# A change to a kernel

A Trainium2 kernel in raw Bass. Each change is traced through the code before it is run; then its result is given, and at the end why.

## The inputs

The reference program's inputs, by name, type and shape:

~~~text
L0_attn_x: float32 [16, 256, 128]
L0_attn_Wq: float32 [128, 128]
L0_attn_Wk: float32 [128, 128]
L0_attn_Wv: float32 [128, 128]
L0_attn_Wbeta: float32 [128, 4]
L0_attn_Wo: float32 [128, 128]
L0_attn_g_norm: float32 [32]
L0_ffn_W_r: float32 [128, 128]
L0_ffn_W_k: float32 [128, 128]
L0_ffn_W_v: float32 [128, 128]
L0_ffn_mu_r: float32 [128]
L0_ffn_mu_k: float32 [128]
L1_attn_Wq: float32 [8, 16, 128, 64]
L1_attn_bq: float32 [8, 16, 64]
L1_attn_Wk: float32 [8, 16, 128, 64]
L1_attn_bk: float32 [8, 16, 64]
L1_attn_Wv: float32 [8, 16, 128, 64]
L1_attn_bv: float32 [8, 16, 64]
L1_attn_Wo: float32 [8, 1024, 128]
L1_attn_bo: float32 [8, 128]
L1_attn_ln1_s: float32 [8, 128]
L1_attn_ln1_b: float32 [8, 128]
L1_attn_W1: float32 [8, 128, 512]
L1_attn_b1: float32 [8, 512]
L1_attn_W2: float32 [8, 512, 128]
L1_attn_b2: float32 [8, 128]
L1_attn_ln2_s: float32 [8, 128]
L1_attn_ln2_b: float32 [8, 128]
L1_ffn_weight: float32 [128, 128]
L1_ffn_ln_gamma: float32 [128]
L1_ffn_ln_beta: float32 [128]
L2_attn_Wq: float32 [128, 128]
L2_attn_bq: float32 [128]
L2_attn_Wk: float32 [128, 128]
L2_attn_bk: float32 [128]
L2_attn_Wv: float32 [128, 128]
L2_attn_bv: float32 [128]
L2_ffn_wi_w: float32 [512, 128]
L2_ffn_wo_w: float32 [128, 512]
L2_ffn_lora_As: float32 [8, 16, 128]
L2_ffn_lora_Bs: float32 [8, 512, 16]
L2_ffn_top_k_indices: int32 [2]
L2_ffn_top_k_values: float32 [2]
L3_attn_Wq: float32 [128, 128]
L3_attn_bq: float32 [128]
L3_attn_Wk: float32 [128, 128]
L3_attn_bk: float32 [128]
L3_attn_Wv: float32 [128, 128]
L3_attn_bv: float32 [128]
L3_attn_Wpos: float32 [128, 128]
L3_attn_Wout: float32 [128, 128]
L3_attn_bout: float32 [128]
L3_attn_u_bias: float32 [16, 8]
L3_attn_v_bias: float32 [16, 8]
L3_attn_ln_gamma: float32 [128]
L3_attn_ln_beta: float32 [128]
L3_ffn_w_gate: float32 [352, 128]
L3_ffn_w_up: float32 [352, 128]
L3_ffn_w_down: float32 [128, 352]
~~~

## The kernel

This version passes the check below. Parts that the changes do not touch are left out, as marked.

~~~python
import math
from contextlib import ExitStack
import concourse.bass as bass
import numpy as np
from concourse import mybir
F32 = mybir.dt.float32
I32 = mybir.dt.int32
BF16 = mybir.dt.bfloat16
ALU = mybir.AluOpType
ACT = mybir.ActivationFunctionType
AX = mybir.AxisListType
P = 128
B, T, D = 16, 256, 128
# ... lines 14 to 16 left out
NQ = GT // T
TQ = T // P
# ... lines 19 to 61 left out
    def __init__(self, sem, per=1, credit=0, base=0):
        self.sem, self.per, self.credit, self.base = sem, per, credit, base
    def wait(self, eng, t, k=None):
        eng.wait_ge(self.sem, t * self.per + ((self.per if k is None else k) + self.credit + self.base))
# ... lines 66 to 71 left out
class Step:
    def __init__(self, ev, at):
        self.sem, self.ev, self.at = ev.sem, ev, at
    def wait(self, eng, t, b=None):
        self.ev.wait(eng, t, self.at[(b or len(self.at)) - 1])
# ... lines 77 to 119 left out
def macaron(nc, A, out, stages=STAGES):
    ctx = ExitStack()
    with ctx:
# ... lines 123 to 128 left out
        def ev(name, per=1, credit=0, by=None, after=None):
            old = evs.get(after)
            if old:
                e = Ev(old.sem, per, credit, old.ended(G * stages.count(after_stage[after[:2]])) - credit)
            else:
                e = Ev(sem(name), per, credit)
                if credit:
                    grants.append((by, e))
            evs[name] = e
            return e
        arena = sb("arena", [P, ARENA])
        taken = {}
        def stage_memory(stage):
            def scratch(name, shape):
                size = math.prod(shape[1:])
                at = taken.get(stage, 0)
                taken[stage] = at + size
                assert taken[stage] <= ARENA, (stage, name, taken[stage])
                a = arena[0:shape[0], at:at + size]
# ... lines 148 to 262 left out
        packed_dram = nc.dram_tensor("packed_dram", (NQ, 2, 3, P, T), BF16, kind="Internal").ap()
# ... lines 264 to 872 left out
        if "attn0" in used:
# ... lines 874 to 941 left out
            at = order.index(("i21", 0))
            order[at:at + 2] = [("i21", 0), ("it5", 0), ("i21", 1), ("it5", 1)]
# ... lines 944 to 949 left out
            a0_ocopied = ev("a0_ocopied")
            a0_out = ev("a0_out")
# ... lines 952 to 956 left out
        def attn0(n, rep):
# ... lines 958 to 961 left out
            SYS = QT * H0 * P // DK0
            HEAD_ROWS = range(DK0 - 2, DK0 - 5, -1)
            def blk(k):
                return slice(k * DK0, (k + 1) * DK0)
            def of_seq(b):
                return slice(b * TQ * H0, (b + 1) * TQ * H0)
# ... lines 968 to 1039 left out
            def heads_act(i, done):
                def fn(g):
# ... lines 1042 to 1051 left out
                    last.then_inc(done.sem, 1)
                return fn
            def gram_pe(g):
                a0_zq.wait(nc.tensor, g)
                for j in range(QT):
# ... lines 1057 to 1062 left out
                    at = slice(j * P, (j + 1) * P)
                    nc.tensor.matmul(four(bank[:, 3 - j % 2, :]), a0_T[:, g % 3, 1, at], a0_Z[:, :, at],
                                     start=True, stop=True).then_inc(a0_gram.sem, 1)
            def agram_pe(g):
                a0_zk.wait(nc.tensor, g)
                for j in range(QT):
# ... lines 1069 to 1072 left out
                    at = slice(j * P, (j + 1) * P)
                    nc.tensor.matmul(four(bank[:, 3 - j % 2, :]), a0_T[:, g % 3, 1, at], a0_Z[:, :, at],
# ... lines 1075 to 1127 left out
            def ship_sync(sp):
                half = lambda i: slice(i * SYS, (i + 1) * SYS)
                for g in range(G + 1):
# ... lines 1131 to 1135 left out
                    if g >= 1:
                        v = inverse_dram[(g - 1) % 2]
                        a0_sub.wait(sp, g - 1)
                        for i in range(2):
                            sp.dma_start(v.rearrange("(s i e) -> i s e", i=2, e=DK0 * DK0 // 2)[i],
                                         a0_Xs[half(i), :]).then_inc(a0_xsent, 16)
                    if g < G:
                        for i in range(2):
                            sp.dma_start(a0_As[half(i), :], d.rearrange("(s e) -> s e", s=SYS)).then_inc(a0_loaded, 16)
                    if g >= 1:
# ... lines 1146 to 1149 left out
                        for k, at in ((0, 0), (2, 1)):
                            sp.dma_start(a0_I02[k * DK0:(k + 1) * DK0, :, at * DK0:(at + 1) * DK0],
# ... lines 1152 to 1278 left out
            def err_act(b, c):
                def fn(g):
                    a0_p["e1" if c else "err"].wait(nc.scalar, g, b + 1)
                    if g >= 1 and not c:
                        a0_out.wait(nc.scalar, g - 1)
# ... lines 1284 to 1370 left out
            def out_act(g):
                a0_oturned.wait(nc.scalar, g)
                a0_p["o"].wait(nc.scalar, g)
                nc.scalar.activation(a0_oT[:], bank[:, g % 2, :], ACT.Copy).then_inc(a0_ocopied.sem, 1)
            def out_pe(g):
                a0_ocopied.wait(nc.tensor, g)
# ... lines 1377 to 1380 left out
                last.then_inc(a0_out.sem, 1)
            def add_dve(g):
                a0_out.wait(nc.vector, g)
# ... lines 1384 to 1547 left out
        def attn1(n, rep):
# ... lines 1549 to 1558 left out
            def weights_sync(sp):
                def one_layer(layer):
# ... lines 1561 to 1563 left out
                    for half, done in enumerate((a1_half0, a1_half1)):
                        if not first:
                            a1_proj.wait(sp, layer * G - 1, NP1 // 2 * (half + 1))
                        for k in "kqv":
                            src = one(f"W{k}").rearrange("l h d k -> d (l h) k")[:, 8 * half:8 * half + 8, :]
                            sp.dma_start(w1p[k][:, half * H:(half + 1) * H].rearrange("p (h k) -> p h k", h=8), src)\
                                .then_inc(done, 16)
# ... lines 1571 to 1969 left out
                    apart(e)
                def bias_h2(layer):
                    if not isinstance(layer, int):
                        a1_zt.wait(e, layer * G - 1)
                        apart(e)
                    nc.scalar.activation(bd1[:, 3:6], per_d(3, 3, layer), ACT.Copy).then_inc(a1_bias_h2, 1)
                    e.wait_ge(a1_bias_h2, layer + 1)
                    apart(e)
                over_layers(e, NL1, lambda layer: steps(layer)[1], [bias_qkv, bias_y, bias_h, bias_h2],
                            lambda: nc.scalar.preload_act_table_set("natural_log_exp_and_others"))
            def program_dve(e):
                for step in (stats_dve, apply_dve):
                    for g in range(2):
                        step(g, g)
                def bias_qv(layer):
                    if not isinstance(layer, int):
                        a1_read["q"].wait(e, layer * G - 1)
                        a1_read["v"].wait(e, layer * G - 1)
                    nc.vector.tensor_copy(bq1[:], cols_qk[:, bass.ds((NL1 + layer) * NB1, NB1)])
                    nc.vector.tensor_copy(bv1[:], cols_v1[:, bass.ds(layer * NB1, NB1)]).then_inc(a1_bias_own, 1)
                    e.wait_ge(a1_bias_own, layer + 1)
                over_layers(e, NL1, lambda layer: steps(layer)[2], [bias_qv])
                over_groups(e, [(0, fin_dve)])
            def program_pool(e):
                for g in range(2):
                    rstd_pool(g, g)
                over_layers(e, NL1, lambda layer: steps(layer)[3], NO_HOOKS)
                a1_zt.wait(e, NL1 * G - 1)
                over_groups(e, [(0, fin_pool)])
            programs["sync"].append(weights_sync)
            programs["tensor"].append(program_pe)
            programs["scalar"].append(program_act)
            programs["vector"].append(program_dve)
            programs["gpsimd"].append(program_pool)
        H3, DH3, ST, NS3 = 16, 8, 32, 4
        SPLITS = 3
        KP3 = SPLITS * SPLITS * DH3
        KA3 = KP3 + SPLITS
        if "attn3" in used:
            scratch = stage_memory("attn3")
            def half_scratch(name, shape):
                return scratch(name, shape[:-1] + [shape[-1] // 2]).bitcast(BF16)
            by_channel = lambda a: a.rearrange("(h d) c -> d h c", d=DH3)
            w3 = {k: load(f"w3{k}", [P, P], A[f"L3_attn_W{k}"]) for k in ("v", "out")}
            w3.update((k, load(f"w3{k}", [P, P], by_channel(A[f"L3_attn_W{k}"]))) for k in ("q", "k", "pos"))
            gb3 = sb("gb3", [P, 2])
            loads.append((gb3[:, 0:1], A["L3_attn_ln_gamma"].rearrange("(c o) -> c o", o=1)))
            loads.append((gb3[:, 1:2], A["L3_attn_ln_beta"].rearrange("(c o) -> c o", o=1)))
            rows3 = sb("rows3", [1, TQ, P])
            for j in range(TQ):
                loads.append((rows3[:, j, :], A["L3_attn_bout"].rearrange("(a d) -> a d", a=1)))
            bcol3 = sb("bcol3", [P, 5])
            for i, b in enumerate(("bq", "bk")):
                loads.append((bcol3[:, i:i + 1], by_channel(A[f"L3_attn_{b}"].rearrange("(c o) -> c o", o=1))))
            for i, b in enumerate(("u_bias", "v_bias")):
                loads.append((bcol3[:, 2 + i:3 + i], A[f"L3_attn_{b}"].rearrange("h (k o) -> k h o", o=1)))
            loads.append((bcol3[:, 4:5], A["L3_attn_bv"].rearrange("(c o) -> c o", o=1)))
            SC3 = DH3 ** -0.5
            b3 = sb("b3", [P, 2])
            a3_shift = sb("a3_shift", [P, H3])
            shift_row = sb("shift_row", [H3, D])
            shift_rest = sb("shift_rest", [H3, D])
            shift_split = sb("shift_split", [H3, 2, SPLITS, D], BF16)
            wqT3, wkT3, wvT3, woT3 = (sb(f"w3{k}T", [P, P]) for k in ("q", "k", "v", "out"))
            turns += [(w3["q"][:], [(wqT3[:], None)]), (w3["k"][:], [(wkT3[:], SC3)]),
                      (w3["v"][:], [(wvT3[:], None)]), (w3["out"][:], [(woT3[:], None)])]
            pos_split = sb("pos_split", [P, 2, SPLITS, D], BF16)
            pos_rest = sb("pos_rest", [P, D])
            a3_pos = sb("a3_pos", [KA3, 2, H3, D], BF16)
            a3_qkp = half_scratch("a3_qkp", [P, NQ, 2, H3, T])
            a3_v = scratch("a3_v", [P, NQ, TQ, H3, ST])
            a3_m = scratch("a3_m", [P, 2, 2 * T])
            a3_R = scratch("a3_R", [P, 4, T])
            a3_p = scratch("a3_p", [P, 4, TQ, T])
            a3_pT = scratch("a3_pT", [P, 8, TQ, T])
            a3_ng = scratch("a3_ng", [P, 4, TQ])
            a3_cT = scratch("a3_cT", [P, NQ, NS3, T])
            a3_inv = scratch("a3_inv", [P, TQ, H3])
            a3_cn = scratch("a3_cn", [P, TQ, D])
            a3_cnT = scratch("a3_cnT", [P, T])
# ... lines 2050 to 2056 stand in the diff
            a3_turned_shift = sem("a3_turned_shift")
            a3_shift_made = sem("a3_shift_made")
            a3_pos_kept = sem("a3_pos_kept")
            a3_pos_loaded = sem("a3_pos_loaded")
            a3_cleared = sem("a3_cleared")
            a3_qk_psum = ev("a3_qk_psum", per=NQ, after="a0_ss")
            a3_v_psum = ev("a3_v_psum", per=NQ, after="a0_rnd")
            a3_x1 = ev("a3_x1", per=2 * NQ, after="a0_proj")
            a3_r1 = ev("a3_r1", per=2 * NQ, after="a0_kept")
            a3_x2 = ev("a3_x2", per=2 * NQ, after="a0_turned")
            a3_x3 = ev("a3_x3", per=2 * NQ, credit=2, by="gpsimd", after="a0_act_step")
            a3_vc = ev("a3_vc", per=NQ, after="a0_unit")
            a3_kept = [ev(f"a3_kept{k}", per=16 * NQ, credit=16, by="vector") for k in range(2)]
            a3_packed = [sem(f"a3_packed{b}") for b in range(NQ)]
            a3_A = ev("a3_A", per=U3, after="a0_gram")
            a3_mul = ev("a3_mul", per=U3, credit=1, by="vector", after="a0_ready")
            a3_rot = ev("a3_rot", per=U3, credit=2, by="gpsimd", after="a0_vbd")
            a3_s = ev("a3_s", per=U3, credit=U3, by="tensor", after="a0_osq")
            a3_neg = ev("a3_neg", per=U3, after="a0_masked")
            a3_exp = ev("a3_exp", per=U3, credit=2, by="scalar", after="a0_tcopied")
            a3_turned = ev("a3_turned", per=U3, credit=4, by="tensor", after="a0_zq")
            a3_copied = ev("a3_copied", per=U3, credit=1, by="scalar", after="a0_zk")
            a3_pv = ev("a3_pv", per=U3, credit=U3, by="tensor", after="a0_ornd")
            a3_ctx = ev("a3_ctx", per=NS3 * NQ, credit=1, by="scalar", after="a0_agram")
            a3_back = ev("a3_back", per=TQ * NQ, after="a0_acopied")
            a3_invd = ev("a3_invd", per=NQ, after="a0_diagd")
            a3_normed = ev("a3_normed", per=NQ, after="a0_sub")
            a3_again = ev("a3_again", per=NQ, after="a0_icd")
            a3_acopied = ev("a3_acopied", per=NQ, after="a0_spread")
            a3_out = ev("a3_out", per=NQ, after="a0_pe_step")
            a3_half = ev("a3_half", credit=1, by="vector", after="a0_onorm")
            def attn3_shift_dve(dve):
                nc.vector.tensor_tensor(b3[:, 0:1], bcol3[:, 0:1], bcol3[:, 2:3], ALU.add)
                nc.vector.tensor_scalar(b3[:, 1:2], bcol3[:, 1:2], SC3, None, ALU.mult).then_inc(a3_w, 1)
                nc.vector.tensor_scalar(a3_shift[:], table[:, C_HEAD:C_HEAD + H3], bcol3[:, 3:4], None, ALU.mult)\
                    .then_inc(a3_shifted, 1)
                dve.wait_ge(a3_shifted, 1)
                nc.vector.scalar_tensor_tensor(a3_shift[:], table[:, C_HEAD:C_HEAD + H3], bcol3[:, 2:3], a3_shift[:],
                                               ALU.mult, ALU.subtract).then_inc(a3_shifted, 1)
            prepare["sums"].append(attn3_shift_dve)
            def attn3_weights_dve(dve):
                dve.wait_ge(a3_turned_shift, 1)
                nc.vector.tensor_scalar(shift_row[:], bank[0:H3, 4, 0:D], -1.0, None, ALU.mult)\
                    .then_inc(a3_shifted, 1)
            def attn3_weights_pe(pe):
                pe.wait_ge(a3_shifted, 2)
                nc.tensor.matmul(bank[0:H3, 4, 0:D], a3_shift[:], w3["pos"][:], start=True, stop=True)\
                    .then_inc(a3_turned_shift, 1)
            def split_weights(src, rest, split, made, pool):
                pairs = lambda a: a.rearrange("p (f two) -> p f two", two=2)
                nc.gpsimd.tensor_copy(split[:, 0, 0, :], src).then_inc(made, 1)
                pool.wait_ge(made, 1)
                nc.gpsimd.tensor_tensor(rest, src, split[:, 0, 0, :], ALU.subtract).then_inc(made, 1)
                pool.wait_ge(made, 2)
                nc.gpsimd.tensor_copy(split[:, 0, 1, :], rest).then_inc(made, 1)
                pool.wait_ge(made, 3)
                nc.gpsimd.tensor_tensor(split[:, 0, 2, :], rest, split[:, 0, 1, :], ALU.subtract).then_inc(made, 1)
                pool.wait_ge(made, 4)
                for i in range(SPLITS):
                    now, other = pairs(split[:, 0, i, :]), pairs(split[:, 1, i, :])
                    nc.gpsimd.tensor_copy(other[:, :, 0], now[:, :, 1])
                    last = nc.gpsimd.tensor_copy(other[:, :, 1], now[:, :, 0])
                last.then_inc(made, 1)
            def attn3_pos_pool(pool):
                pool.wait_ge(consts_loaded, 16 * (len(loads) - FIRST_LOADS))
                split_weights(w3["pos"][:], pos_rest[:], pos_split, a3_pos_made, pool)
                pool.wait_ge(a3_shifted, 3)
                split_weights(shift_row[:], shift_rest[:], shift_split, a3_shift_made, pool)
            def by_split(part, width):
                rows = part.rearrange("j (d h) t -> (j d) h t", d=DH3).rearrange("r h t -> r (h t)")
                return rows.unsqueeze(0).to_broadcast([SPLITS, SPLITS * DH3, H3 * width])
            def by_other(part, width):
                rows = part.rearrange("(d h) t -> d (h t)", d=DH3)
                return rows.unsqueeze(0).to_broadcast([SPLITS, DH3, H3 * width])
            def attn3_pos_sync(sp):
                sp.wait_ge(a3_pos_made, 5)
                sp.dma_start(pos_dram.rearrange("x i p f -> p x i f"), pos_split[:]).then_inc(a3_pos_kept, 16)
                sp.wait_ge(a3_shift_made, 5)
                sp.dma_start(shift_dram.rearrange("x i h f -> h x i f"), shift_split[:]).then_inc(a3_pos_kept, 16)
                sp.wait_ge(a3_pos_kept, 32)
                for x in range(2):
                    rows = a3_pos[:, x, :, :].rearrange("r h f -> r (h f)")
                    sp.dma_start(rows[0:KP3], by_split(pos_dram[x], D)).then_inc(a3_pos_loaded, 16)
                    sp.dma_start(rows[KP3:KA3], shift_dram[x].rearrange("i h f -> i (h f)")).then_inc(a3_pos_loaded, 16)
            prepare["vector"].append(attn3_weights_dve)
            prepare["tensor"].append(attn3_weights_pe)
            prepare["ended"].append(lambda pe: pe.wait_ge(a3_shifted, 3))
            prepare["gpsimd"].append(attn3_pos_pool)
            prepare["sync"].append(attn3_pos_sync)
        def attn3(n, rep):
            stats_dve, rstd_pool, apply_dve, _, _ = ln_steps(n, 1e-5)
            stats2_dve, rstd2_pool, apply2_dve, transpose_pe = second_ln(n, 1e-5, ln2_reps[0])
            ln2_reps[0] += 1
            QQ, KK = 0, 1
            def affine_act(g, u):
                xt_psum.wait(nc.scalar, g + n * G)
                nc.scalar.activation(xT[:, u, :, 1:1 + T], bank[:, u, :].rearrange("p (s t) -> p s t", s=NQ),
                                     ACT.Identity, bias=gb3[:, 1:2], scale=gb3[:, 0:1]).then_inc(xt_ready.sem, 1)
            def home(u, b, tail=False):
                return bank[:, u if (b == 1) != tail else 1 - u, :]
            def proj_pe(b):
                def fn(g, u):
                    s = g + rep * G
                    xt_ready.wait(nc.tensor, g + n * G)
                    if b:
                        a3_half.wait_free(nc.tensor, s)
                    else:
                        x_written.wait(nc.tensor, g + n * G - 2)
                    moving = xT[:, u, b, 1:1 + T]
                    nc.tensor.matmul(bank[:, 5, 0:T], wqT3[:], moving, start=True, stop=True)
                    nc.tensor.matmul(bank[:, 5, T:2 * T], wkT3[:], moving, start=True, stop=True)\
                        .then_inc(a3_qk_psum.sem, 1)
                    for j in range(TQ):
                        dst = home(u, b)[:, j * D:(j + 1) * D]
                        last = nc.tensor.matmul(dst, xT_tile(u, b * TQ + j), wvT3[:], start=True, stop=True)
                    last.then_inc(a3_v_psum.sem, 1)
                return fn
            def cols(k):
                return bank[:, 5, T:2 * T] if k == KK else bank[:, 5, 0:T]
            def first_act(b, ks):
                def fn(g, u):
                    s = g + rep * G
                    a3_qk_psum.wait(nc.scalar, s, b + 1)
                    for k in ks:
                        a3_kept[k].wait_free(nc.scalar, s, 16 * (b + 1))
                        nc.scalar.activation(a3_split[:, k, 0, :], cols(k), ACT.Identity, bias=b3[:, k:k + 1])\
                            .then_inc(a3_x1.sem, 1)
                return fn
            def rest_dve(b, ks):
                def fn(g, u):
                    s = g + rep * G
                    a3_x1.wait(nc.vector, s, 2 * (b + 1))
                    for k in ks:
                        a3_x3.wait_free(nc.vector, s, 2 * b + k + 1)
                        nc.vector.scalar_tensor_tensor(a3_rest[:, k, :], cols(k), b3[:, k:k + 1], a3_split[:, k, 0, :],
                                                       ALU.add, ALU.subtract).then_inc(a3_r1.sem, 1)
                return fn
            def split_pool(b, k):
                def fn(g, u):
                    s = g + rep * G
                    at = 2 * b + k + 1
                    a3_r1.wait(nc.gpsimd, s, at)
                    apart(nc.gpsimd)
                    nc.gpsimd.tensor_copy(a3_split[:, k, 1, :], a3_rest[:, k, :]).then_inc(a3_x2.sem, 1)
                    a3_x2.wait(nc.gpsimd, s, at)
                    nc.gpsimd.tensor_tensor(a3_split[:, k, 2, :], a3_rest[:, k, :], a3_split[:, k, 1, :], ALU.subtract)\
                        .then_inc(a3_x3.sem, 1)
                return fn
            def pack_sync(b):
                def fn(g, u):
                    s = g + rep * G
                    a3_s.wait(nc.sync, s - 1, H3 * (b + 1))
                    a3_x3.wait(nc.sync, s, 2 * b + QQ + 1)
# ... lines 2210 to 2220 stand in the diff
                    s = g + rep * G
                    a3_s.wait(nc.scalar, s - 1, H3 * (b + 1))
                    a3_x3.wait(nc.scalar, s, 2 * b + KK + 1)
                    apart(nc.scalar)
                    nc.scalar.dma_start(packed_dram[b, KK].rearrange("i p t -> p i t"), a3_split[:, KK, :, :])\
                        .then_inc(a3_kept[KK].sem, 16)
                return fn
            def keys_in_act(b):
                def fn(g, u):
                    s = g + rep * G
                    a3_kept[KK].wait(nc.scalar, s, 16 * (b + 1))
                    apart(nc.scalar)
                    packed = a3_qkp[:, b, KK, :, :].rearrange("r h t -> r (h t)")
                    nc.scalar.dma_start(packed[0:KP3], by_split(packed_dram[b, KK], T)).then_inc(a3_packed[b], 16)
                return fn
            def values_act(b):
                def fn(g, u):
                    s = g + rep * G
                    a3_v_psum.wait(nc.scalar, s, b + 1)
                    a3_pv.wait(nc.scalar, s - 1, H3 * (b + 1))
                    nc.scalar.activation(a3_v[:, b, :, :, 0:DH3].rearrange("p q h k -> p (q h) k"),
                                         home(u, b)[:, 0:TQ * D].rearrange("p (n k) -> p n k", k=DH3), ACT.Copy)\
                        .then_inc(a3_vc.sem, 1)
                return fn
            def rot_pe(w):
# ... lines 2246 to 2253 stand in the diff
                        last = nc.tensor.matmul(bank[:, 4, x * T:(x + 1) * T], a3_pos[:, x, h, :], q,
                                                start=True, stop=True)
                    last.then_inc(a3_A.sem, 1)
                return fn
            def rot_dve(w):
                def fn(g, u):
                    s = g + rep * G
                    a3_A.wait(nc.vector, s, w + 1)
                    a3_rot.wait_free(nc.vector, s, w + 1)
                    nc.vector.tensor_tensor(a3_m[:, w % 2, :], bank[:, 4, :], table[:, C_COS:C_COS + 2 * T], ALU.mult)\
                        .then_inc(a3_mul.sem, 1)
                return fn
            def rot_pool(w):
                def fn(g, u):
                    s = g + rep * G
                    a3_mul.wait(nc.gpsimd, s, w + 1)
                    a3_s.wait(nc.gpsimd, s, w - 3)
                    nc.gpsimd.tensor_tensor(a3_R[:, w % 4, :], a3_m[:, w % 2, 0:T], a3_m[:, w % 2, T:2 * T], ALU.add)\
                        .then_inc(a3_rot.sem, 1)
                return fn
            def scores_pe(w):
                b, h = w // H3, w % H3
                def fn(g, u):
                    s = g + rep * G
                    a3_rot.wait(nc.tensor, s, w + 1)
                    a3_exp.wait_free(nc.tensor, s, w + 1)
                    for i in range(TQ):
                        dst = bank[:, 6 + w % 2, i * T:(i + 1) * T]
                        nc.tensor.matmul(dst, a3_R[:, w % 4, i * P:(i + 1) * P], table[:, C_KEYS:C_KEYS + T],
                                         start=True, stop=False)
                        last = nc.tensor.matmul(dst, a3_qkp[0:KP3, b, QQ, h, i * P:(i + 1) * P],
                                                a3_qkp[0:KP3, b, KK, h, :], start=False, stop=True)
                    last.then_inc(a3_s.sem, 1)
                return fn
            def max_dve(w):
                def fn(g, u):
                    s = g + rep * G
                    a3_s.wait(nc.vector, s, w + 1)
                    nc.vector.tensor_reduce(a3_ng[:, w % 4, :], bank[:, 6 + w % 2, :].rearrange("p (i t) -> p i t", i=TQ),
                                            AX.X, ALU.max, negate=True).then_inc(a3_neg.sem, 1)
                return fn
            def exp_act(w):
                def fn(g, u):
                    s = g + rep * G
                    a3_neg.wait(nc.scalar, s, w + 1)
                    a3_turned.wait_free(nc.scalar, s, w + 1)
                    for i in range(TQ):
                        last = nc.scalar.activation(a3_p[:, w % 4, i, :], bank[:, 6 + w % 2, i * T:(i + 1) * T],
                                                    ACT.Exp, bias=a3_ng[:, w % 4, i:i + 1])
                    last.then_inc(a3_exp.sem, 1)
                return fn
            def turn_pe(w):
                def fn(g, u):
                    s = g + rep * G
                    a3_exp.wait(nc.tensor, s, w + 1)
                    a3_copied.wait_free(nc.tensor, s, w + 1)
                    for j in range(TQ):
                        for i in range(TQ):
                            last = nc.tensor.transpose(bank[:, 2, j * T + i * P:j * T + (i + 1) * P],
                                                       a3_p[:, w % 4, i, j * P:(j + 1) * P], ident)
                    last.then_inc(a3_turned.sem, 1)
                return fn
            def copy_act(w):
                def fn(g, u):
                    s = g + rep * G
                    a3_turned.wait(nc.scalar, s, w + 1)
                    a3_pv.wait(nc.scalar, s, w - 7)
                    nc.scalar.activation(a3_pT[:, w % 8, :, :].rearrange("p j t -> p (j t)"), bank[:, 2, :], ACT.Copy)\
                        .then_inc(a3_copied.sem, 1)
                return fn
            def pv_pe(w):
                b, h = w // H3, w % H3
                def fn(g, u):
                    s = g + rep * G
                    a3_copied.wait(nc.tensor, s, w + 4)
                    if h == 0:
                        a3_vc.wait(nc.tensor, s, b + 1)
                    a3_ctx.wait_free(nc.tensor, s, w // 4 + 1)
                    for j in range(TQ):
                        for k in range(4):
                            at = k * ST
                            one = nc.tensor.matmul(bank[at:at + ST, 3, 0:T], a3_v[:, b, j, h + k, :],
# ... lines 2336 to 2339 left out
            def ctx_act(w):
                b, i = w // H3, w % H3 // 4
# ... lines 2342 to 2362 left out
            def norm_dve(b):
                def fn(g, u):
                    s = g + rep * G
                    strips = lambda j: tail_home(u, b, j).rearrange("p (h k) -> p h k", k=ST)
                    for j in range(TQ):
                        a3_back.wait(nc.vector, s, b * TQ + j + 1)
                        last = nc.vector.reciprocal(a3_inv[:, j, :], strips(j)[:, :, DH3:DH3 + 1]
                                                    .rearrange("p h k -> p (h k)"))
                    last.then_inc(a3_invd.sem, 1)
                    a3_invd.wait(nc.vector, s, b + 1)
                    for j in range(TQ):
                        last = nc.vector.tensor_tensor(a3_cn[:, j, :].rearrange("p (h k) -> p h k", k=DH3),
                                                       strips(j)[:, :, 0:DH3],
                                                       a3_inv[:, j, :].unsqueeze(2).to_broadcast([P, H3, DH3]),
                                                       ALU.mult)
                    last.then_inc(a3_normed.sem, 1)
                return fn
            def again_pe(b):
                def fn(g, u):
                    s = g + rep * G
                    a3_normed.wait(nc.tensor, s, b + 1)
                    for j in range(TQ):
                        last = nc.tensor.transpose(home(u, b, tail=True)[:, j * P:(j + 1) * P], a3_cn[:, j, :], ident)
                    last.then_inc(a3_again.sem, 1)
                return fn
            def again_act(b):
                def fn(g, u):
                    s = g + rep * G
                    a3_again.wait(nc.scalar, s, b + 1)
                    nc.scalar.activation(a3_cnT[:], home(u, b, tail=True)[:, 0:T], ACT.Identity, bias=bcol3[:, 4:5])\
                        .then_inc(a3_acopied.sem, 1)
                return fn
            def out_pe(b):
                def fn(g, u):
                    s = g + rep * G
                    a3_acopied.wait(nc.tensor, s, b + 1)
                    nc.tensor.matmul(bank[:, 5, 0:T], ones[0:1, :], rows3[:].rearrange("p j d -> p (j d)"),
                                     start=True, stop=False)
                    for j in range(TQ):
                        last = nc.tensor.matmul(bank[:, 5, j * D:(j + 1) * D], a3_cnT[:, j * P:(j + 1) * P], woT3[:],
                                                start=False, stop=(j == TQ - 1))
                    last.then_inc(a3_out.sem, 1)
                return fn
            def add_dve(b):
                def fn(g, u):
                    a3_out.wait(nc.vector, g + rep * G, b + 1)
                    at = x[:, bass.ds(g * QT + b * TQ, TQ), :]
                    nc.vector.tensor_tensor(at, bank[:, 5, 0:T].rearrange("p (q d) -> p q d", q=TQ), at, ALU.add)\
                        .then_inc(x_written.sem if b else a3_half.sem, 1)
                return fn
            pe, dve, act, pool = [], [], [], []
            def of(parts, fn, w):
                parts.append((1 - w // U3, fn(w % U3)))
            for w in range(U3):
                b, v = w // H3, w % H3
                ahead, behind = (1 - b, (b + 1) % NQ), (2 - b, (b + 1) % NQ)
                of(pe, scores_pe, w)
                of(pe, rot_pe, w + 2)
                if v == 0:
                    pe.append((ahead[0], proj_pe(ahead[1])))
                if v == 6:
                    pe.append((behind[0], back_pe(behind[1])))
                if v == 9:
                    pe.append((behind[0], again_pe(behind[1])))
                if v == 11:
                    pe.append((behind[0], out_pe(behind[1])))
                if w == 13:
                    pe.append((0, transpose_pe))
                of(pe, turn_pe, w - 2)
                if w % 4 == 2:
                    of(pe, pv_pe, w - 6)
                of(dve, max_dve, w)
                of(dve, rot_dve, w + 2)
                if v == 2:
                    dve.append((ahead[0], rest_dve(ahead[1], (QQ, KK))))
                if v == 7:
                    dve.append((behind[0], norm_dve(behind[1])))
                if v == 13:
                    dve.append((behind[0], add_dve(behind[1])))
                for at, fn in ((4, stats_dve), (6, apply_dve), (8, stats2_dve), (11, apply2_dve)):
                    if w == at:
                        dve.append((0, fn))
                if (w - 4) % 4 == 3:
                    of(act, ctx_act, w - 4)
                of(act, copy_act, w - 2)
                of(act, exp_act, w)
                if v == 1:
                    act.append((ahead[0], first_act(ahead[1], (QQ, KK))))
                if v == 4:
# ... lines 2452 to 2459 stand in the diff
                    act.append((0, affine_act))
                of(pool, rot_pool, w + 2)
                if v in (3, 4):
                    pool.append((ahead[0], split_pool(ahead[1], v - 3)))
                if w == 5:
                    pool.append((0, rstd_pool))
                if w == 9:
                    pool.append((0, rstd2_pool))
            def program_pool(e):
                if n:
                    x_written.wait(e, n * G - 1)
                nc.gpsimd.memset(a3_v[:], 0.0).then_inc(a3_cleared, 1)
                e.wait_ge(a3_cleared, 3 * rep + 1)
                for b in range(NQ):
                    last = nc.gpsimd.memset(a3_qkp[64:P, b, QQ, :, :], 1.0)
                last.then_inc(a3_cleared, 1)
                e.wait_ge(a3_cleared, 3 * rep + 2)
                nc.gpsimd.memset(a3_v[:, :, :, :, DH3:DH3 + 1], 1.0).then_inc(a3_cleared, 1)
                over_groups(e, pool)
            def program_act(e):
                e.wait_ge(a3_cleared, 3 * rep + 3)
                e.wait_ge(a3_w, 1)
                over_groups(e, act)
            def program_dve(e):
                e.wait_ge(a3_w, 1)
                over_groups(e, dve)
            def program_pe(e):
                e.wait_ge(a3_pos_loaded, 16 * 4)
                over_groups(e, pe)
            def program_sync(e):
                for g in range(G):
                    for b in range(NQ):
                        pack_sync(b)(g, g % 2)
            programs["sync"].append(program_sync)
            programs["vector"].append(program_dve)
            programs["gpsimd"].append(program_pool)
            programs["tensor"].append(program_pe)
            programs["scalar"].append(program_act)
        ln2_reps = [0]
        emit = {"ffn0": ffn0, "ffn1": ffn1, "ffn2": ffn2, "ffn3": ffn3, "attn2": attn2, "attn3": attn3, "attn0": attn0, "attn1": attn1}
        reps = {}
        for n, name in enumerate(stages):
            emit[name](n, reps.get(name, 0))
            reps[name] = reps.get(name, 0) + 1
        mu1_done = sem("mu1_done")
        zeroed = sem("zeroed")
        def grant(eng, name):
            for by, e in grants:
                if by == name:
                    e.grant(eng)
        with nc.Block() as block:
            @block.sync
            def _(sp):
                sp.dma_start(table[:], A["table"]).then_inc(table_loaded, 16)
                with nc.allow_non_contiguous_dma(reason="columns of biases"):
                    for dst, src in loads[:FIRST_LOADS]:
                        sp.dma_start(dst, src).then_inc(first_loaded, 16)
                    sp.dma_start(x[:], A["L0_attn_x"].rearrange("b (k p) d -> p (b k) d", p=P)).then_inc(loaded, 16)
                    for dst, src in loads[FIRST_LOADS:]:
                        sp.dma_start(dst, src).then_inc(consts_loaded, 16)
                for f in programs["sync"]:
                    f(sp)
                x_written.wait(sp, len(stages) * G - 1)
                sp.dma_start(out.rearrange("b (k p) d -> p (b k) d", p=P), x[:]).then_inc(stored, 16)
                sp.wait_ge(stored, 16)
            @block.tensor
            def _(pe):
                grant(pe, "tensor")
                pe.wait_ge(table_loaded, 16)
                pe.wait_ge(first_loaded, 16 * FIRST_LOADS)
                for i, (src, _) in enumerate(turns[:FIRST_TURNS]):
                    if i >= 2:
                        pe.wait_ge(copied, i - 1)
                    rows, cols = src.shape
                    nc.tensor.transpose(bank[0:cols, i % 2, 0:rows], src, ident[0:rows, 0:rows]).then_inc(turned, 1)
                pe.wait_ge(copied, FIRST_TURNS)
                for f in programs["tensor"]:
                    f(pe)
            @block.vector
            def _(dve):
# ... lines 2540 to 2586 left out
~~~

## The check

Each version is built for the chip and then run in the instruction-level simulator with its race detector on. The run must end, and the outputs must be finite and agree with the reference within bounds. A version can fail by a data race, a semaphore race, a deadlock, NaN or inf, wrong values, a read of memory that it has not written, or a refusal by the build. The simulator fills memory that was never written with NaN and refuses most reads of bytes that still belong to an earlier tile.

## Change 1, to the kernel above

~~~diff
--- before.py
+++ after.py
@@ -2050,7 +2050,7 @@
             a3_split = half_scratch("a3_split", [P, 2, SPLITS, T])
             a3_rest = scratch("a3_rest", [P, 2, T])
             U3 = H3 * NQ
-            NPK = 16 * (SPLITS + 1)
+            NPK = 2 * 16 * (SPLITS + 1)
             a3_w = sem("a3_w")
             a3_pos_made = sem("a3_pos_made")
             a3_shifted = sem("a3_shifted")
@@ -2210,11 +2210,17 @@
                     nc.sync.dma_start(packed_dram[b, QQ].rearrange("i p t -> p i t"), a3_split[:, QQ, :, :])\
                         .then_inc(a3_kept[QQ].sem, 16)
                     a3_kept[QQ].wait(nc.sync, s, 16 * (b + 1))
+                    a3_kept[KK].wait(nc.sync, s, 16 * (b + 1))
                     packed = a3_qkp[:, b, QQ, :, :].rearrange("r h t -> r (h t)")
-                    for i in range(SPLITS):
-                        at = i * SPLITS * DH3
-                        nc.sync.dma_start(packed[at:at + SPLITS * DH3], by_other(packed_dram[b, QQ, i], T))\
-                            .then_inc(a3_packed[b], 16)
+                    for half in range(2):
+                        cut = slice(half * H3 // 2 * T, (half + 1) * H3 // 2 * T)
+                        for i in range(SPLITS):
+                            at = i * SPLITS * DH3
+                            nc.sync.dma_start(packed[at:at + SPLITS * DH3, cut],
+                                              by_other(packed_dram[b, QQ, i], T)[:, :, cut])\
+                                .then_inc(a3_packed[b], 16)
+                        nc.sync.dma_start(a3_qkp[:, b, KK, :, :].rearrange("r h t -> r (h t)")[0:KP3, cut],
+                                          by_split(packed_dram[b, KK], T)[:, :, cut]).then_inc(a3_packed[b], 16)
                 return fn
             def keys_out_act(b):
                 def fn(g, u):
@@ -2246,8 +2252,8 @@
                 b, h = w // H3, w % H3
                 def fn(g, u):
                     s = g + rep * G
-                    if h == 0:
-                        nc.tensor.wait_ge(a3_packed[b], s * NPK + NPK)
+                    if h % (H3 // 2) == 0:
+                        nc.tensor.wait_ge(a3_packed[b], s * NPK + (NPK if h else NPK // 2))
                     a3_mul.wait_free(nc.tensor, s, w + 1)
                     q = a3_qkp[0:KA3, b, QQ, h, :]
                     for x in range(2):
@@ -2452,8 +2458,6 @@
                     act.append((ahead[0], values_act(ahead[1])))
                 if v == 6:
                     act.append((ahead[0], keys_out_act(ahead[1])))
-                if v == 8:
-                    act.append((ahead[0], keys_in_act(ahead[1])))
                 if v == 10:
                     act.append((behind[0], again_act(behind[1])))
                 if w == 14:
~~~

### Trace

1. The diff, hunk by hunk.
   - `NPK` goes from 16*4 = 64 to 2*16*4 = 128. It scales the waits on the `a3_packed[b]` semaphores.
   - `pack_sync`: an added sync wait on `a3_kept[KK]`; the three query loads per `b` become six half-width loads into `a3_qkp[:, b, QQ]`; two key loads into `a3_qkp[0:72, b, KK]` are added on the sync queue. All eight increment `a3_packed[b]` by 16.
   - `rot_pe`: the tensor wait at `h == 0` becomes one at `h == 0` for `NPK // 2` and one at `h == 8` for `NPK`.
   - The act schedule drops `keys_in_act` at `v == 8`.

2. Shapes and slices. `cut = slice(half * H3 // 2 * T, ...)`: half 0 gives 0*16//2*256 = 0 to 2048, half 1 gives 2048 to 4096. The row is H3*T = 4096 wide, so a half holds heads 0 to 7 or 8 to 15. `by_other` has shape [3, 8, 4096] and is cut to [3, 8, 2048], 24 rows, against destination rows `at:at + 24`. `by_split` is [3, 24, 4096] cut to [3, 24, 2048], 72 rows, against `[0:KP3]` with KP3 = 3*3*8 = 72. The ranges cover the old regions exactly, and rows 72 to 74 of QQ are still the memset ones. Both ends are DRAM and SBUF, and there is no cast. Nothing is refused here.

3. Are the keys in DRAM before sync reads them? `a3_kept[KK]` is incremented by `keys_out_act` with 16. Sync waits `a3_kept[KK].wait(nc.sync, s, 16 * (b + 1))`, which is s*32 + 16(b+1) + credit 16. For s = 0, b = 0 that is 32: the vector grant of 16 and the DMA's 16. Could the `b = 1` key store already be in flight and help meet 32? That store waits for `a3_x3`, hence for the split made after `first_act(1)`, and `first_act` does `a3_kept[k].wait_free(nc.scalar, s, 32)`. Taking `wait_free` as the wait without the credit, that is value 32, which needs the whole `b = 0` store. So only one key store is ever in flight, and the new wait is met by its own store.

4. Does that wait form a cycle? Sync now stops until act issues `keys_out_act` at `v == 6`. Act's store waits on `a3_s` of s-1 and on `a3_x3` from Pool. `first_act` at `v == 1` waits on `a3_kept[QQ]`, whose store sync issues before the new wait. Tensor's `rot_pe` for the next `b` waits for the packed loads, and sync's inputs come from the preceding half of the schedule: `proj_pe` at v = 0, `first_act` at 1, `rest_dve` at 2, `split_pool` at 3 and 4, `keys_out_act` at 6. None of these needs `rot_pe` of the next `b`. No cycle.

5. Overwrites. The key loads write `a3_qkp[.., b, KK]`, last read by `scores_pe` of round s-1. `pack_sync` has `a3_s.wait(nc.sync, s - 1, H3 * (b + 1))` at its head, so all 16 heads of that `b` were scored. The next key store to `packed_dram[b, KK]` must follow the sync read of it: `keys_out_act` waits for the same `a3_s` count, and score 15 of that `b` follows the `h == 8` wait for the full count. That closes too.

6. The removed act block. `keys_in_act` did its own wait on `a3_kept[KK]`, an `apart`, and one load of 16. The count before was 3 sync + 1 act = 4 loads = 64 = old `NPK`. The count now is 2*(3 + 1) = 8 loads = 128 = new `NPK`. The totals agree per round, so the counters do not drift: round 0 ends at 128, round 1 at 256, round s at (s+1)*128.

7. The split wait. `nc.tensor.wait_ge(a3_packed[b], s * NPK + (NPK if h else NPK // 2))`. For s = 0, b = 0: h = 0 waits for 64, h = 8 waits for 128. Round 1: 192, then 256. Which increments make 64? The eight loads, in issue order: Q0, Q1, Q2, K for half 0, then Q0, Q1, Q2, K for half 1. Nothing stands between the fourth and the fifth: the loop `for half in range(2)` has no wait. All eight are in flight together and all add to the one semaphore `a3_packed[b]`.

8. Does the sync queue make the first four finish first? The Trainium skill's page "DMA: Bandwidth & Descriptors" states that completion is not FIFO per issuing engine, and that with two DMAs in flight on one semaphore a wait can pass before the earlier one has fully landed, because the later one's engine completions fill the count. Concretely, increments of half 1's loads can help make 64 while the half 0 key load (72 rows) is still writing. The loads also have different row counts (24 and 72) and so different lengths.

9. Does something else order the tensor engine behind half 0? After the `h == 0` wait, `rot_pe` reads `a3_qkp[0:KA3, b, QQ, h, :]` for h = 0, and `scores_pe` reads `a3_qkp[0:KP3, b, KK, h, :]` for h = 0. `scores_pe` waits on `a3_rot` and `a3_exp`, which derive from `rot_pe`, not from the loads. The full wait comes only at `rot_pe` with h = 8, after heads 0 to 5 at least are scored. Nothing in the printed lines closes the gap. In the earlier version 64 needed all four loads, so no subset could meet the wait. Elsewhere in this kernel two halves get their own semaphores, `a1_half0` and `a1_half1`.

10. Does the `h == 8` wait suffer too? 128 needs all eight loads of the round, and the next round's loads wait for `a3_s` counts that come after it. It is sound.

11. Weighing. Shapes, totals, the new sync wait, overwrites and progress hold up. The one fault is the wait for half the count, which increments of either half's loads can meet. It is present in the first round for every `b` and does not depend on a particular schedule for a detector that compares what can satisfy the wait. Its consequence would be an unordered read of `a3_qkp`, but the ambiguous wait is met first. The forecast is a semaphore race on `a3_packed[b]` at the `h == 0` wait.

Verdict before the run: it fails with a semaphore race (chance of passing: 8 in 100).

### Result

The version failed with a semaphore race.

~~~text
SemaphoreRace: PE (I-5735) waits for semaphore $252 a3_packed0 >= 64, which can be met by SP (I-327) (incremented it to 16), SP (I-328) (incremented it to 32), SP (I-329) (incremented it to 48), SP (I-330) (incremented it to 64) and also by SP (I-331) (incremented it to 80), SP (I-332) (incremented it to 96), SP (I-333) (incremented it to 112), SP (I-334) (incremented it to 128): on hardware the wait may pass after either.
~~~

## Trying a fix

Steps 7 and 8 found it: PE (I-5735) waits for `a3_packed0 >= 64`, and any of SP I-327 to I-334 can count toward it. Half 1's loads must follow half 0's completion. A wait on sync supplies that order without another semaphore; `a3_packed0` is already $252.

~~~diff
--- before.py
+++ after.py
@@ -2214,4 +2214,6 @@
                     packed = a3_qkp[:, b, QQ, :, :].rearrange("r h t -> r (h t)")
                     for half in range(2):
+                        if half:
+                            nc.sync.wait_ge(a3_packed[b], s * NPK + NPK // 2)
                         cut = slice(half * H3 // 2 * T, (half + 1) * H3 // 2 * T)
                         for i in range(SPLITS):
~~~

The last four loads are now issued only after the first four have supplied `NPK // 2`, so their increments are ordered after those that the `h == 0` wait counts. The next round follows the `h == 8` wait through `a3_s`. Sync waits only for loads it has issued, so no cycle arises, and no semaphore or memory is added. The remaining risk is a hidden race around the moved key loads or `a3_kept[KK]`; the printed waits appear to order both. Chance of passing: 88 in 100.

The patched version passed the check.

The run confirms that half 1's loads, issued after half 0's count, cure the race in the simulator (not run on a chip). The order is more than needed: the two halves' loads no longer overlap. The cause's "Half 1's loads must follow half 0's completion" holds only while both halves share `a3_packed[b]`; a separate semaphore per half, as with `a1_half0` and `a1_half1`, would also make the count unambiguous.

## Why change 1 failed

The rule that decides it is on the Trainium skill's page "DMA: Bandwidth & Descriptors": completion is not FIFO per issuing engine, and DMAs in flight on one semaphore can fill each other's count. Before the change, a round's four loads made exactly the count awaited, so every load had to land.

A chip would be exposed too (not run): tensor could read half 0 of `a3_qkp` before it lands. By that page HWDGE adds 16 − k at once. If k is 3, from the sources' leading dimension of `SPLITS`, the eight loads of a round in the failing version add 104 as they are issued, without waiting for any data.

The trace in hindsight. Steps 7 and 8 decided it, and they hold. Step 3 took the meaning of `wait_free` from left-out lines and marked it as an assumption. The patched version keeps the added `a3_kept[KK]` wait, the slices and the overwrite ordering, and passes, which settles the doubts of steps 2 to 5 for the simulator only. Step 10 on the `h == 8` wait agrees with the message, which names only the `h == 0` wait, and with the pass, since the patched version keeps both tensor waits as they were.

To carry over. When a batch of DMAs on one semaphore is split so that a consumer waits for part of the count, check whether later DMAs of the batch can be issued before the counted ones have all landed; if so, the partial count proves nothing about which ones landed.
